# A change to a kernel

A Trainium2 kernel in Tile. Each change is traced through the code before it is run; then its result is given, and at the end why.

## The inputs

The reference program's inputs, by name, type and shape:

~~~text
x: float32 [16, 128, 256]
ctx_512: float32 [16, 128, 128]
itok_BxS2xS_0_7: int32 [16, 128, 128]
L0_attn_W_Q: float32 [16, 256, 64]
L0_attn_b_Q: float32 [16, 64]
L0_attn_W_K: float32 [16, 256, 64]
L0_attn_b_K: float32 [16, 64]
L0_attn_W_V: float32 [16, 256, 64]
L0_attn_b_V: float32 [16, 64]
L0_attn_W_O: float32 [16, 64, 256]
L0_attn_b_O: float32 [256]
L0_xattn_proj_in: float32 [8, 512, 256]
L0_xattn_proj_out: float32 [8, 256, 512]
L0_ffn_router_w: float32 [256, 16]
L0_ffn_wg_r: float32 [16, 256, 64]
L0_ffn_wu_r: float32 [16, 256, 64]
L0_ffn_wd_r: float32 [16, 64, 256]
L0_ffn_wg_s: float32 [2, 256, 128]
L0_ffn_wu_s: float32 [2, 256, 128]
L0_ffn_wd_s: float32 [2, 128, 256]
L1_attn_Wqkv: float32 [256, 768]
L1_attn_Wproj: float32 [256, 256]
L1_attn_bproj: float32 [256]
L1_xattn_Wq: float32 [256, 256]
L1_xattn_bq: float32 [256]
L1_xattn_Wk: float32 [128, 256]
L1_xattn_bk: float32 [256]
L1_xattn_Wv: float32 [128, 256]
L1_xattn_bv: float32 [256]
L1_xattn_Wo: float32 [256, 256]
L1_xattn_bo: float32 [256]
L1_ffn_gate_w: float32 [8, 256]
L1_ffn_gate_b: float32 [8]
L1_ffn_rms_w: float32 [8]
L1_ffn_w1: float32 [8, 256, 512]
L1_ffn_b1: float32 [8, 512]
L1_ffn_w2: float32 [8, 512, 256]
L1_ffn_b2: float32 [8, 256]
~~~

## The kernel

This version passes the check below. Parts that the changes do not touch are left out, as marked.

~~~python
from contextlib import ExitStack, nullcontext
import concourse.bass as bass
import concourse.tile as tile
from concourse import mybir
from concourse.masks import make_identity
from concourse._compat import with_exitstack
F32 = mybir.dt.float32
I32 = mybir.dt.int32
AF = mybir.ActivationFunctionType
ALU = mybir.AluOpType
AX = mybir.AxisListType
P = 128
D = 256
KC = D // P
NB = 16
GB = 4
HB = 2 * GB
TILES = 32
NG = NB // GB
T = GB * P
NH = 16
EPS = 1e-5
EPS_RMS = 2.0 ** -23
@with_exitstack
def kernel_body(ctx: ExitStack, tc: tile.TileContext, a: dict, out: bass.AP):
    nc = tc.nc
    cp = ctx.enter_context(tc.tile_pool(name="const", bufs=1))
    wp = ctx.enter_context(tc.tile_pool(name="dense", bufs=2))
    ap = ctx.enter_context(tc.tile_pool(name="attn", bufs=3))
    xp = ctx.enter_context(tc.tile_pool(name="acts", bufs=NG))
    p2 = ctx.enter_context(tc.tile_pool(name="p2", bufs=2))
    p3 = ctx.enter_context(tc.tile_pool(name="p3", bufs=3))
    p4 = ctx.enter_context(tc.tile_pool(name="p4", bufs=4))
    dp = ctx.enter_context(tc.tile_pool(name="dram", bufs=NG, space=bass.MemoryType.DRAM))
    sp = ctx.enter_context(tc.tile_pool(name="small", bufs=4))
    ps = ctx.enter_context(tc.tile_pool(name="psum", bufs=2, space=bass.MemoryType.PSUM))
    def bank(tag):
        return ps.tile([P, T], F32, tag=tag, name=f"ps{tag}")
    recent = [None]
    def mm(*args, **how):
        recent[0] = nc.tensor.matmul(*args, **how)
        return recent[0]
    def transpose(out_, in_):
        n = in_.shape[0]
        return nc.tensor.transpose(out_, in_, ident[:n, :n])
    def joined(first):
        return nullcontext() if first else tc.high_priority()
    def together(first, *steps):
        for step in steps:
            tc.add_manual_dep(
                first.ins, step.ins.name,
                mybir.DependencyInfo(mybir.DependencyClass.Sync, mybir.DependencyReason.DATA),
                reason="together",
            )
    def load_x(g):
        x = xp.tile([P, GB, D], F32, tag="x", name="x")
        nc.sync.dma_start(
            out=x, in_=a["x"][g * GB:(g + 1) * GB].rearrange("b p d -> p b d")
        )
        return x
    def load_w(tag, size, name, *parts, bufs=None, later=False):
        w = (ap if tag == "attn" else wp).tile([P, size], F32, tag=tag, name=name, bufs=bufs)
        views, at = [], 0
        for part in parts:
            p_, r, c = part.shape
            v = w[:, at:at + r * c].rearrange("p (r c) -> p r c", r=r)
            step = nc.sync.dma_start(out=v, in_=part)
            if later:
                together(step, recent[0])
            views.append(v)
            at += r * c
        return views
    def load_up(name, *parts):
        return load_w("up", 1024, name, *parts, bufs=3)
    def load_down(name, *parts):
        return load_w("down", 14 * P, name, *parts)
    def load_quad(j):
        cols = slice(j * D, (j + 1) * D)
        return load_w(
            "attn", 2048, f"wquad{j}", a["L0_attn_W_Q"][:, :, cols], a["L0_attn_W_K"][:, :, cols],
            a["L0_attn_W_V"][:, :, cols], a["L0_attn_W_O"][:, 2 * j:2 * j + 2, :],
        )
    def load_shared():
        return load_up("wgs", a["L0_ffn_wg_s"], a["L0_ffn_wu_s"]) + load_down(
            "wds", a["L0_ffn_wd_s"]
        )
    xs = [load_x(0)] + [None] * (NG - 1)
    first_quads = [load_quad(j) for j in range(2)]
    ident = cp.tile([P, P], F32, tag="ident", name="ident")
    make_identity(nc, ident)
    ones = cp.tile([P, P], F32, tag="ones", name="ones")
# ... lines 92 to 95 left out
    mhalf = cp.tile([P, GB], F32, tag="mhalf", name="mhalf")
    nc.gpsimd.memset(mhalf, -0.5)
    def keep_where(t, pattern, base, mult, fill):
        nc.gpsimd.affine_select(
            out=t, in_=t, pattern=pattern, compare_op=ALU.is_ge,
            fill=fill, base=base, channel_multiplier=mult,
        )
    def mask(name, fill, width):
        t = cp.tile([P, P], F32, tag=name, name=name)
        nc.gpsimd.memset(t, 3.0e38)
        if width is None:
            keep_where(t, [[-1, P]], 0, 1, fill)
        else:
            keep_where(t, [[-1, P]], width, 1, fill)
            keep_where(t, [[1, P]], width, -1, fill)
        return t
    causal = mask("causal", -100000.0, None)
    band = mask("band", -1000000000.0, 8)
    hm = cp.tile([P, 8], F32, tag="hm", name="hm")
    hm4 = cp.tile([P, 4], F32, tag="hm4", name="hm4")
    even = cp.tile([P, 2], F32, tag="even", name="even")
# ... lines 117 to 119 left out
    nc.vector.tensor_tensor(hm4, hm[:, 0:4], hm[:, 4:8], ALU.add)
    nc.vector.tensor_reduce(even, hm.rearrange("p (r k) -> p k r", k=2), AX.X, ALU.add)
    order = cp.tile([P, GB, 16], F32, tag="order", name="order")
    nc.gpsimd.iota(
# ... lines 124 to 126 left out
    before = cp.tile([P, P], F32, tag="before", name="before")
    nc.gpsimd.memset(before, 1.0)
    keep_where(before, [[1, P]], -1, -1, 0.0)
    def count(name, shape, pattern, rows=0):
        t = cp.tile(shape, F32, tag=name, name=name)
        nc.gpsimd.iota(
            t, pattern=pattern, base=0, channel_multiplier=rows,
            allow_small_or_imprecise_dtypes=True,
        )
        return t
    full = count("full", [P, 16, HB], [[0, 16], [P, HB]])
    numbers = count("numbers", [P, TILES], [[1, TILES]])
    def const(name, shape, src):
        t = cp.tile(shape, F32, tag=name, name=name)
        nc.gpsimd.dma_start(out=t, in_=src)
        return t
    def spread(name):
        n = a[name].shape[1]
        return const("b_" + name, [P, n], a[name].to_broadcast([P, n]))
    bq0 = const("bq0", [P, 8], a["L0_attn_b_Q"])
    bk0 = const("bk0", [P, 8], a["L0_attn_b_K"])
# ... lines 148 to 160 left out
    UNTIL = "until"
    class Stream:
        def __init__(self, gen):
            self.gen, self.at, self.can, self.share, self.over = gen, 0.0, None, 0.0, False
    class Weaver:
        def __init__(self):
            self.now = 0.0
            self.short = []
        def piece(self, t):
# ... lines 170 to 177 left out
            elif isinstance(got, tuple):
                t.at = got[1]
            else:
                self.now += got
                return got
            return 0.0
        def weave(self, main, side=None, us=(1.0, 1.0), last=False):
            main.share = 0.0
            if side is not None:
                side.share = 0.0
            while not main.over or (last and self.short):
                mains = [t for t in (main, side) if t is not None and not t.over]
                free = [t for t in self.short + mains if t.can is None or t.can()]
                assert free, "nothing can go on"
                ready = [t for t in free if t.at <= self.now]
                if ready:
                    t = min(ready, key=lambda t: (t in mains, t.share))
                else:
                    t = min(free, key=lambda t: t.at)
                t.share += self.piece(t) / us[t is side]
                if t.over and t in self.short:
                    self.short.remove(t)
    weaver = Weaver()
    def transposed(x, xT=None):
        if xT is None:
            xT = xp.tile([P, KC, T], F32, tag="xT", name="xT")
        for c in range(KC):
            pt = bank("H")
            for b in range(GB):
                transpose(pt[:, b * P:(b + 1) * P], x[:, b, c * P:(c + 1) * P])
            if c == 0:
                nc.vector.tensor_copy(xT[:, c, :], pt)
            else:
                last = nc.scalar.copy(xT[:, c, :], pt)
        return xT, last
    class Norm:
        def __init__(self, x):
            self.x = x
            self.mv = sp.tile([P, GB, 2], F32, tag="mv", name="mv")
        def bias(self, row):
            nc.gpsimd.tensor_tensor(
                self.x, self.x, row.unsqueeze(1).to_broadcast([P, GB, D]), ALU.add
            )
        def add(self, b, y, scale=None, last=True, later=False):
            r = self.x[:, b, :]
            if scale is None:
                step = nc.vector.tensor_tensor(r, y, r, ALU.add)
            else:
                step = nc.vector.scalar_tensor_tensor(
                    out=r, in0=y, scalar=scale, in1=r, op0=ALU.mult, op1=ALU.add
# ... lines 228 to 230 left out
            if last:
                st = sp.tile([P, 6], F32, tag="st", name="st")
                nc.vector.bn_stats(st, r)
                nc.vector.bn_aggr(self.mv[:, b, :], st)
        def done(self, first=0, n=GB):
            at = slice(first, first + n)
            ve = sp.tile([P, GB], F32, tag="ve", name="ve")
            nc.vector.tensor_scalar(ve[:, at], self.mv[:, at, 1], EPS, None, ALU.add)
            rstd = sp.tile([P, GB], F32, tag="rstd", name="rstd")
            nc.gpsimd.tensor_tensor(rstd[:, at], ve[:, at], mhalf[:, at], ALU.pow)
            for b in range(first, first + n):
                nc.vector.tensor_scalar(
                    self.x[:, b, :], self.x[:, b, :],
                    self.mv[:, b, 0:1], rstd[:, b:b + 1], ALU.subtract, ALU.mult,
                )
    def project(pt, w, cols, xT):
        for c in range(KC):
            mm(pt, lhsT=w[:, c, cols], rhs=xT[:, c, :], start=c == 0, stop=c == KC - 1)
    def load_ctx(g):
        cx = p2.tile([P, GB, P], F32, tag="cx", name="cx", bufs=1)
        nc.sync.dma_start(
            out=cx, in_=a["ctx_512"][g * GB:(g + 1) * GB].rearrange("b k s -> k b s")
        )
        return cx
    def values(xT, w, k):
        v = p3.tile([P, GB, D], F32, tag="v", name="v")
# ... lines 257 to 261 left out
                        pv[:, i, :], lhsT=xT[:, c, (b + i) * P:(b + i + 1) * P],
                        rhs=w[:, c, :], start=c == 0, stop=c == k - 1,
                    )
            nc.vector.tensor_copy(v[:, b:b + 2, :], pv)
            yield 0.86 * k
        return v
    def softmax(s, seen):
        n = 2 * s.shape[2]
        e = p3.tile([P, n, P], F32, tag="p", name="e")
        scores = e.rearrange("p (s h) k -> p s h k", s=2)
        if seen is not None:
            nc.vector.tensor_tensor(
                scores, s, seen.unsqueeze(1).unsqueeze(1).to_broadcast([P, 2, n // 2, P]), ALU.min
            )
            s = scores
        nmax = sp.tile([P, n], F32, tag="nmax", name="nmax")
        nc.vector.tensor_reduce(
            nmax.rearrange("p (s h) -> p s h", s=2), s, AX.X, ALU.max, negate=True
        )
        total = sp.tile([P, n], F32, tag="total", name="total")
        for h in range(n):
            nc.scalar.activation(
                e[:, h, :], s[:, h // (n // 2), h % (n // 2), :],
                AF.Exp, bias=nmax[:, h:h + 1], accum_out=total[:, h:h + 1],
            )
        inv = sp.tile([P, n], F32, tag="inv", name="inv")
        nc.vector.reciprocal(inv, total)
        nc.gpsimd.tensor_tensor(e, e, inv.unsqueeze(2).to_broadcast([P, n, P]), ALU.mult)
        return e
    def weights_T(e):
        pt = bank("O").rearrange("p (h q) -> p h q", h=4)
        for h in range(4):
            transpose(pt[:, h, :], e[:, h, :])
        eT = p4.tile([P, 4, P], F32, tag="pt", name="eT")
        return eT, nc.scalar.copy(eT, pt)
    xTs = [None] * NG
    heads0 = {}
    def attention0(x, g):
        norm = Norm(x)
        norm.bias(bo0)
        def project_quad(g, j):
            wq, wk, wv, wo = first_quads[j] if g == 0 and j < 2 else load_quad(j)
            xT = xTs[g]
            qT = p2.tile([P, 2, T], F32, tag="qT", name="qT")
            kT = p2.tile([P, 2, T], F32, tag="kT", name="kT")
            for i in range(2):
# ... lines 308 to 315 left out
                project(pk, wk, cols, xT)
                nc.scalar.activation(kT[:, i, :], pk, AF.Identity, bias=bk0[:, c:c + 1])
                yield 3.44
            v = yield from values(xT, wv, KC)
            heads0[g, j] = qT, kT, v, wo
        def scores(j, b):
            qT, kT, _, _ = heads0[g, j]
            at = slice(b * P, (b + 1) * P)
            s = ps.tile([P, 2, T], F32, tag="S", name="psS", bufs=1)[:, :, :D].rearrange(
# ... lines 325 to 335 left out
        def output(j, b, zT):
            po = bank("H")[:, :D]
            for i in range(2):
                mm(po, lhsT=zT[:, i, :], rhs=heads0[g, j][3][:, i, :], start=i == 0, stop=i == 1)
            norm.add(b, po, last=j == 3)
        if (g, 0) not in heads0:
            yield from project_quad(g, 0)
        units = [(j, b) for j in range(4) for b in range(GB)]
        e, eT, zT, at = {}, {}, {}, {}
        for n in range(len(units) + 5):
            if n < 16:
                j, b = units[n]
                e[n] = scores(j, b)
                at["e", n] = weaver.now + 9.0
                yield 0.6
            m = n - 2
            if m in e:
                yield UNTIL, at["e", m]
                eT[m], _ = weights_T(e.pop(m))
                at["t", m] = weaver.now + 2.5
                yield 0.5
            m = n - 5
# ... lines 358 to 362 left out
            if m in eT:
# ... lines 364 to 376 left out
                zT[m] = p3.tile([P, 2, P], F32, tag="z", name="zT")
                nc.vector.tensor_tensor(
                    zT[m], pz, bv0[:, 2 * j:2 * j + 2].unsqueeze(2).to_broadcast([P, 2, P]), ALU.add
                )
                at["z", m] = weaver.now + 2.5
                yield 0.6
            if n < 16 and (n < 12 or g + 1 < NG):
                j, b = units[n]
                if b == 0:
                    ahead = project_quad(g, j + 1) if j < 3 else project_quad(g + 1, 0)
                yield next(ahead)
                if b == 3:
                    assert next(ahead, None) is None
        assert not e and not eT and not zT
        norm.done()
    def attention16(x, qT, kT, v, bv, wo, bo, seen):
        norm = Norm(x)
        norm.bias(bo)
        def scores(b, c):
            at = slice(b * P, (b + 1) * P)
            kb = p2.tile([P, 4, P], F32, tag="kb", name="kb")
            nc.gpsimd.tensor_tensor(
                kb, kT[:, c, at].unsqueeze(1).to_broadcast([P, 4, P]),
                hm4.unsqueeze(2).to_broadcast([P, 4, P]), ALU.mult,
            )
            yield UNTIL, weaver.now + 2.0
            s = ps.tile([P, 2, T], F32, tag="S", name="psS", bufs=1)
            for k in range(2):
                rows = slice(64 * k, 64 * k + 64)
                with joined(k == 0):
# ... lines 407 to 409 left out
                    )
            return softmax(s.rearrange("p s (h k) -> p s h k", h=4), seen)
        def weigh(b, c, eT):
            pz = bank("O")[:, :D].rearrange("p (k q) -> p k q", k=2)
# ... lines 414 to 423 left out
            if c == 0:
                zT[b] = p3.tile([P, 2, P], F32, tag="z", name="zT16")
            half_z = p2.tile([P, P], F32, tag="hz", name="hz")
            if bv is None:
                nc.scalar.activation(half_z, pz[:, 0, :], AF.Copy, scale=even[:, 0:1])
            else:
                nc.scalar.activation(
                    half_z, pz[:, 0, :], AF.Identity, scale=even[:, 0:1], bias=bv[:, c:c + 1]
                )
            nc.vector.scalar_tensor_tensor(
# ... lines 434 to 436 left out
        def output(b):
            po = bank("H")[:, :D]
            for k in range(KC):
                mm(po, lhsT=zT[b][:, k, :], rhs=wo[:, k, :], start=k == 0, stop=k == KC - 1)
            norm.add(b, po)
        units = [(b, c) for b in range(GB) for c in range(2)]
        e, eT, zT, at = {}, {}, {}, {}
        for n in range(len(units) + 5):
            if n < 8:
                e[n] = yield from scores(*units[n])
                at["e", n] = weaver.now + 16.0
                yield 1.06
            m = n - 2
            if m in e:
                yield UNTIL, at["e", m]
                got = e.pop(m)
                eT[m] = [weights_T(got[:, 4 * k:4 * k + 4, :]) for k in range(2)]
                at["t", m] = weaver.now + 3.5
                yield 1.0
            m = n - 4
            if ("z", m) in at and units[m][1] == 1:
                yield UNTIL, at["z", m]
                output(units[m][0])
                yield 0.86
            m = n - 3
            if m in eT:
                yield UNTIL, at["t", m]
                weigh(*units[m], eT.pop(m))
                at["z", m] = weaver.now + 3.0
                yield 0.63
        norm.done()
    def queries16(xT, w, bias):
        qT = p2.tile([P, KC, T], F32, tag="qT", name="qT")
        for c in range(KC):
            pq = bank("H")
            project(pq, w, slice(c * P, (c + 1) * P), xT)
            if bias is None:
                nc.vector.tensor_scalar(qT[:, c, :], pq, 0.25, None, ALU.mult)
            else:
                nc.vector.tensor_scalar(
                    qT[:, c, :], pq, bias[:, c:c + 1], 0.25, ALU.add, ALU.mult
                )
            yield 1.72
        return qT
    def attention1(x, xT):
        wqkv, wo = load_w("attn", 2048, "wa1", a["L1_attn_Wqkv"], a["L1_attn_Wproj"])
        qT = yield from queries16(xT, wqkv, None)
        kT = p2.tile([P, KC, T], F32, tag="kT", name="kT")
        for c in range(KC):
            pk = bank("H")
            project(pk, wqkv, slice(D + c * P, D + (c + 1) * P), xT)
            nc.scalar.copy(kT[:, c, :], pk)
            yield 1.72
        v = yield from values(xT, wqkv[:, :, 2 * D:3 * D], KC)
        yield from attention16(x, qT, kT, v, None, wo, bp1, band)
    def cross1(x, xT, g):
        wq, wk, wv, wo = load_w(
            "attn", 2048, "wx1",
            a["L1_xattn_Wq"], a["L1_xattn_Wk"], a["L1_xattn_Wv"], a["L1_xattn_Wo"],
        )
        cx = load_ctx(g)
        pc = bank("H")
        for b in range(GB):
            transpose(pc[:, b * P:(b + 1) * P], cx[:, b, :])
        cT = p2.tile([P, 1, T], F32, tag="it", name="cT", bufs=1)
        nc.vector.tensor_copy(cT[:, 0, :], pc)
        yield 0.5
        qT = yield from queries16(xT, wq, bq1)
        kT = p2.tile([P, KC, T], F32, tag="kT", name="kT")
        for c in range(KC):
            pk = bank("H")
            mm(pk, lhsT=wk[:, 0, c * P:(c + 1) * P], rhs=cT[:, 0, :], start=True, stop=True)
            nc.scalar.activation(kT[:, c, :], pk, AF.Identity, bias=bk1[:, c:c + 1])
            yield 0.86
        v = yield from values(cT, wv, 1)
        yield from attention16(x, qT, kT, v, bv1, wo, bo1, None)
    def accumulate(hidden, down, n, us):
        sums = [bank("M").rearrange("p (b d) -> p b d", b=2) for _ in range(2)]
        acc = [sums[b // 2][:, b % 2, :] for b in range(GB)]
        held = hidden(0)
        yield us
        for i in range(n):
            ahead = hidden(i + 1) if i + 1 < n else None
            yield us
            for b in range(GB):
                step = mm(
                    acc[b], lhsT=held[:, b * P:(b + 1) * P], rhs=down(i),
                    start=i == 0 and b % 2 == 0, stop=i == n - 1, skip_group_check=True,
                )
                if i == 0:
# ... lines 527 to 531 left out
    transposed_by = {}
    def load_blocks(layer, e, g, w):
        if (layer, e) in in_hbm:
            got, = load_down("wb", in_hbm[layer, e])
            return got.rearrange("p s (q d) -> p s q d", q=2)
        raw, = load_w("up", 1024, "raw", w, bufs=3, later=True)
        raw = raw.rearrange("p (q l) (j d) -> p q l j d", l=2, j=2)
        b00, b01, b10, b11 = (raw[:, :, l, j, :] for l in range(2) for j in range(2))
        t = wp.tile([P, 7, 2 * P], F32, tag="down", name="wb0")
        blocks = t.rearrange("p s (q d) -> p s q d", q=2)
        minus = [(4, b01, b00), (5, b11, blocks[:, 4]), (2, blocks[:, 5], b10), (3, b11, b01)]
        for s, one, two in minus:
            step = nc.gpsimd.tensor_tensor(blocks[:, s], one, two, ALU.subtract)
            together(step, *transposed_by[g])
        for s, one in ((0, b00), (1, b10), (6, b11)):
            together(nc.gpsimd.tensor_copy(blocks[:, s], one), *transposed_by[g])
        held = dp.tile([P, 7, 2 * P], F32, tag=f"wb{layer}", name="wbd", bufs=8)
        nc.gpsimd.dma_start(out=held, in_=t)
        in_hbm[layer, e] = held
        return blocks
    def products(load_up_of, blocks_of, hidden, finish):
        acc = p2.tile([P, 7, 2 * P], F32, tag="acc", name="acc", bufs=1)
        up = {0: load_up_of(0)}
        blocks, h, parts = {}, {}, {}
        def sums(e):
            a00, a01, a10, a11 = (
                h[e].rearrange("p (q l) (i t) -> p q l i t", l=2, i=2)[:, :, l, i, :]
                for i in range(2) for l in range(2)
            )
            early = p3.tile([P, 2, 2, 2 * P], F32, tag="cm", name="cm")
            late = p3.tile([P, 2, 2, 2 * P], F32, tag="cm", name="cm")
            s3, s4, s1, s2 = early[:, 0], early[:, 1], late[:, 0], late[:, 1]
            nc.vector.tensor_tensor(s3, a00, a10, ALU.subtract)
            nc.vector.tensor_tensor(s1, a10, a11, ALU.add)
            nc.vector.tensor_tensor(s2, s1, a00, ALU.subtract)
            nc.vector.tensor_tensor(s4, a01, s2, ALU.subtract)
            parts[e] = a00, a01, a11, s3, s1, s2, s4
        def multiply(e, phase):
            pm = bank("M").rearrange("p (s t) -> p s t", s=2)
            slots = range(2 * phase, min(2 * phase + 2, 7))
            for q in range(2):
                for s in slots:
                    step = mm(
                        pm[:, s % 2, :], lhsT=blocks[e][:, s, q, :], rhs=parts[e][s][:, q, :],
                        start=q == 0 and s % 2 == 0, stop=q == 1, skip_group_check=True,
                    )
                    if q == 0:
                        tc.keep_in_program_order(step)
            if (e, phase) == (7, 3):
                return pm[:, 0, :]
            to = acc[:, slots[0]:slots[-1] + 1, :]
            if e == 0:
                nc.vector.tensor_copy(to, pm[:, :len(slots), :])
            else:
                nc.vector.tensor_tensor(to, pm[:, :len(slots), :], to, ALU.add)
        for e in range(9):
            if e < 8:
                blocks[e] = blocks_of(e)
                h[e] = p2.tile([P, 4, T], F32, tag="h", name="h")
            if e > 0:
                sums(e - 1)
            for c in range(4):
                if e < 8:
                    hidden(h[e][:, c, :], up[e], e, c)
                    yield 1.72
                    if c == 1 and e < 7:
                        up[e + 1] = load_up_of(e + 1)
                if e > 0:
                    last = multiply(e - 1, c)
                    yield 1.72 if c < 3 else 0.86
                if e == 8 and c == 2:
                    t = p3.tile([P, 2, 2, 2 * P], F32, tag="cm", name="y")
                    m1, m2, m4, m7, m5, m6, m3 = (acc[:, s, :] for s in range(7))
                    c00, c01, c10, c11 = t[:, 0, 0], t[:, 1, 0], t[:, 0, 1], t[:, 1, 1]
                    nc.vector.tensor_tensor(c11, m1, m6, ALU.add)
                    nc.gpsimd.tensor_tensor(c01, c11, m5, ALU.add)
                    nc.vector.tensor_tensor(c10, c11, m7, ALU.add)
                    nc.vector.tensor_tensor(c11, c10, m5, ALU.add)
                    nc.vector.tensor_tensor(c10, c10, m4, ALU.subtract)
                    nc.gpsimd.tensor_tensor(c01, c01, m3, ALU.add)
                    nc.gpsimd.tensor_tensor(c00, m1, m2, ALU.add)
        nc.vector.tensor_tensor(c01, last, c01, ALU.add)
        finish(t)
    def products_end(t, norm, scale, done):
        yield UNTIL, weaver.now + 2.5
        for i in (1, 0):
            pt = bank("H").rearrange("p (b d) -> p b d", b=2)
            for b in range(2):
                for j in range(2):
                    transpose(pt[:, b, j * P:(j + 1) * P], t[:, j, i, b * P:(b + 1) * P])
            for b in range(2):
                at = 2 * i + b
                norm.add(at, pt[:, b, :], None if scale is None else scale[:, at:at + 1])
            done(norm, 2 * i)
            yield 0.5
    gates_of = {}
    def gates0(g):
        it = p2.tile([P, GB, P], I32, tag="it", name="it", bufs=1)
# ... lines 630 to 632 left out
        cx = load_ctx(g).rearrange("p b s -> p (b s)")
        held = dp.tile([8, T], F32, tag="gates", name="gatesd", bufs=NG)
        for q in range(2):
            chose = []
            for r in range(4):
                t = p4.tile([P, T], F32, tag="cw", name="chose")
                step = nc.vector.scalar_tensor_tensor(
                    out=t, in0=it.rearrange("p b s -> p (b s)"), scalar=float(4 * q + r), in1=cx,
                    op0=ALU.is_equal, op1=ALU.mult,
                )
                together(step, *transposed_by[g])
                chose.append(t)
            yield UNTIL, weaver.now + 3.5
            pg = bank("H")
            for r in range(4):
                mm(
                    pg[32 * r:32 * r + 32, :], lhsT=ones[:, :32], rhs=chose[r],
                    start=True, stop=True,
                )
            sums = p4.tile([P, T], F32, tag="cw", name="sums")
            nc.scalar.copy(sums, pg)
            for r in range(4):
                nc.sync.dma_start(
                    out=held[4 * q + r:4 * q + r + 1, :], in_=sums[32 * r:32 * r + 1, :]
                )
            yield 1.0
        gates_of[g] = held
    def ensemble0(x, xT, g):
        def load(e):
            gt = p2.tile([P, T], F32, tag="sg", name="gt")
            nc.sync.dma_start(out=gt, in_=gates_of[g][e:e + 1, :].to_broadcast([P, T]))
            return load_up(f"we0_{e}", a["L0_xattn_proj_in"][e])[0], gt
        def hidden(h, up, e, c):
            ph = bank("H")
            project(ph, up[0], slice(c * P, (c + 1) * P), xT)
            nc.vector.scalar_tensor_tensor(
                out=h, in0=ph, scalar=0.0, in1=up[1], op0=ALU.max, op1=ALU.mult
            )
        norm = Norm(x)
        yield from products(
            load, lambda e: load_blocks(0, e, g, a["L0_xattn_proj_out"][e]), hidden,
            lambda t: after(
                products_end(t, norm, None, lambda norm, b: norm.done(b, 2)), tail(1, g)
            ),
        )
    def small(tag, n=16, bufs=None):
        return p2.tile([P, GB, n], F32, tag=tag, name=tag, bufs=bufs)
    def narrow(tag):
        return p2.tile([P, GB], F32, tag=tag, name=tag)
    def wide(t, n):
        return t.unsqueeze(2).to_broadcast([P, GB, n])
    routed = {}
    planned = {}
    def route(xT, g):
        pl = bank("H")[:, :GB * 16].rearrange("p (b e) -> p b e", b=GB)
        for b in range(GB):
            for c in range(KC):
                mm(
                    pl[:, b, :], lhsT=xT[:, c, b * P:(b + 1) * P], rhs=rw[:, c, :],
                    start=c == 0, stop=c == KC - 1,
                )
        half = g // 2
        if half not in routed:
            routed[half] = (
                p2.tile([P, 2, HB, 16], F32, tag="r_one", name="r_one", bufs=1),
                p2.tile([P, 2, HB], F32, tag="r_w", name="r_w"),
# ... lines 699 to 701 left out
        nm = narrow("r_nm")
        nc.vector.tensor_reduce(nm, pl, AX.X, ALU.max, negate=True)
        pr = small("r_p", bufs=1)
        nc.vector.tensor_tensor(pr, pl, wide(nm, 16), ALU.add)
        nc.scalar.activation(pr, pr, AF.Exp)
        tot = narrow("r_t")
        nc.vector.tensor_reduce(tot, pr, AX.X, ALU.add)
        nc.vector.reciprocal(tot, tot)
        nc.vector.tensor_tensor(pr, pr, wide(tot, 16), ALU.mult)
        def best(p, k):
            m = narrow(f"r_m{k}")
            nc.vector.tensor_reduce(m, p, AX.X, ALU.max)
            at = small(f"r_at", bufs=1)
            nc.vector.tensor_tensor(at, p, wide(m, 16), ALU.is_equal)
            nc.vector.tensor_tensor(at, at, order, ALU.mult)
            first = narrow(f"r_f{k}")
            nc.vector.tensor_reduce(first, at, AX.X, ALU.min)
            nc.vector.tensor_tensor(ones_of[:, k], at, wide(first, 16), ALU.is_equal)
            return m
# ... lines 721 to 735 left out
    copies = dp.tile([TILES * P, D], F32, tag="copies", name="copies", bufs=1)
    results = dp.tile([TILES * P, D], F32, tag="results", name="results", bufs=1)
    table = dp.tile([16 * P, 4 * P], F32, tag="table", name="table", bufs=1)
    by_expert = table.rearrange("(e p) n -> p e n", p=P)
    def fill_tables():
        yield UNTIL, 80.0
        rows = a["x"].rearrange("b p d -> (b p) d")
        for k in range(TILES // NB):
            nc.sync.dma_start(out=copies[k * NB * P:(k + 1) * NB * P], in_=rows)
            yield UNTIL, weaver.now + 10.0
        to = table.rearrange("(e p) n -> p e n", p=P)
        for c in range(KC):
            for k, w in enumerate(("wg", "wu")):
                nc.sync.dma_start(
                    out=to[:, :, c * P + 64 * k:c * P + 64 * k + 64],
                    in_=a[f"L0_ffn_{w}_r"][:, c, :].rearrange("p (e m) -> p e m", m=64),
                )
                yield UNTIL, weaver.now + 10.0
        to = table.rearrange("(c r k m) n -> r k m c n", r=2, k=2, m=64)
        for r in range(2):
            for k in range(2):
                nc.sync.dma_start(
                    out=to[r, k][:, :, D:2 * D], in_=a["L0_ffn_wd_r"][64 * r:64 * r + 64]
                )
                yield UNTIL, weaver.now + 10.0
    def plan(half):
        one, _ = routed[half]
# ... lines 763 to 771 left out
        def summed(t, length, work):
            step, now = 1, t
            while step < length:
                to = work[0]
                nc.vector.tensor_tensor(
                    to[:, step:], now[:, step:], now[:, :length - step], ALU.add
                )
                nc.vector.tensor_copy(to[:, :step], now[:, :step])
                work, now, step = work[::-1], to, 2 * step
            return now
        work = p4.tile([P, 2, n, 16], F32, tag="cw", name="r_work")
        held = p4.tile([P, 2, n, 16], F32, tag="cw", name="r_slots")
        nc.vector.tensor_copy(held[:, 0], pr[:, 1])
        upto = summed(held[:, 0], n, [work[:, 0], work[:, 1]])
        at = held[:, 1]
        nc.vector.tensor_tensor(at, upto, held[:, 0], ALU.subtract)
        nc.vector.tensor_tensor(at, at, pr[:, 0], ALU.add)
        more = p4.tile([P, 16, HB], F32, tag="cw", name="r_more")
        nc.vector.tensor_tensor(
            more, upto[:, n - 1].unsqueeze(2).to_broadcast([P, 16, HB]), full, ALU.is_gt
        )
        tiles = p2.tile([P, 4, 16], F32, tag="r_tiles", name="r_tiles", bufs=1)
        nc.vector.tensor_reduce(tiles[:, 0], more, AX.X, ALU.add)
        ends = summed(tiles[:, 0], 16, [tiles[:, 1], tiles[:, 2]])
        nc.vector.tensor_tensor(tiles[:, 3], ends, tiles[:, 0], ALU.subtract)
        nc.vector.scalar_tensor_tensor(
            out=at, in0=tiles[:, 3].unsqueeze(1).to_broadcast([P, n, 16]), scalar=float(P),
            in1=at, op0=ALU.mult, op1=ALU.add,
        )
        nc.vector.tensor_tensor(at, at, one, ALU.mult)
        found = p2.tile([P, n + TILES], F32, tag="r_found", name="r_found", bufs=1)
        nc.vector.tensor_reduce(found[:, :n], at, AX.X, ALU.add)
        ended = p4.tile([P, TILES, 16], F32, tag="cw", name="r_ended")
        nc.vector.tensor_tensor(
            ended, ends.unsqueeze(1).to_broadcast([P, TILES, 16]),
            numbers.unsqueeze(2).to_broadcast([P, TILES, 16]), ALU.is_le,
        )
        whose = found[:, n:]
        nc.vector.tensor_reduce(whose, ended, AX.X, ALU.add)
        nc.vector.tensor_scalar(whose, whose, 15.0, None, ALU.min)
        places = p2.tile([P, n + TILES], I32, tag="r_places", name="r_places")
        nc.vector.tensor_copy(places, found)
        sent = []
        for b in range(HB):
            for k in range(2):
# ... lines 817 to 823 left out
                sent.append(step)
                yield UNTIL, weaver.now + 2.0
        planned[half] = places, sent
    def experts0(half):
        groups = (2 * half, 2 * half + 1)
        norms, shared, kept = {}, [], {}
        for g in groups:
            w = {}
            def hidden(i):
                if i == 0:
                    w["g"], w["u"], w["d"] = load_shared()
                cols = slice(i * P, (i + 1) * P)
                pg = bank("H")
                project(pg, w["g"], cols, xTs[g])
                pu = bank("H")
                project(pu, w["u"], cols, xTs[g])
                sg = p2.tile([P, T], F32, tag="sg", name="sg")
                nc.scalar.activation(sg, pg, AF.Tanh, scale=0.5)
                nc.vector.scalar_tensor_tensor(
                    out=sg, in0=sg, scalar=1.0, in1=pg, op0=ALU.add, op1=ALU.mult
                )
                hT = p2.tile([P, T], F32, tag="hT", name="hT")
                shared.append(nc.vector.scalar_tensor_tensor(
                    out=hT, in0=sg, scalar=0.5, in1=pu, op0=ALU.mult, op1=ALU.mult
                ))
                return hT
            acc = yield from accumulate(hidden, lambda i: w["d"][:, i, :], 2, 3.44)
            norms[g] = Norm(xs[g])
            if g == groups[0]:
                kept[g] = p2.tile([P, 7, D], F32, tag="acc", name="kept", bufs=1)
            else:
                kept[g] = wp.tile([P, 7, D], F32, tag="down", name="kept")
# ... lines 856 to 859 left out
        w, rows, xsT, hh, hT, y = {}, {}, {}, {}, {}, {}
        def load_pair(t):
            if t % 2 == 0:
                w[t] = wp.tile([P, 2, 4 * P], F32, tag="up", name="wt", bufs=3)
            else:
                w[t] = p3.tile([P, 2, 4 * P], F32, tag="cm", name="wt")
            for c in range(2):
                j = 2 * HB + 2 * t + c
                steps, (expert,) = nc.values_load_multi_w_load_instructions(
                    places[0:1, j:j + 1], [mybir.EngineType.SP], min_val=0, max_val=15,
                    skip_runtime_bounds_check_because="a count of experts, at most 15",
                )
                if t < 2:
                    together(steps[0], shared[-1])
                nc.sync.dma_start(
                    out=w[t][:, c, :], in_=by_expert[:, bass.ds(expert, 1), :]
                )
        def load_rows(t):
            rows[t // 4] = p2.tile([P, 8, D], F32, tag="h", name="rows")
            for first, n in ((0, 1), (1, 3)) if t == 0 else ((0, 4),):
                at = (t + first) * 2 * P
                step = nc.sync.dma_start(
                    out=rows[t // 4][:, 2 * first:2 * (first + n), :],
                    in_=copies[at:at + n * 2 * P].rearrange("(c p) d -> p c d", p=P),
                )
                together(step, *sent)
        def turn(t):
            pt = bank("H").rearrange("p (c f q) -> p c f q", c=2, f=KC)
            for c in range(2):
                for f in range(KC):
                    transpose(
                        pt[:, c, f, :], rows[t // 4][:, 2 * (t % 4) + c, f * P:(f + 1) * P]
                    )
            xsT[t] = p2.tile([P, 2, KC, P], F32, tag="hT", name="xsT")
            nc.scalar.copy(xsT[t], pt)
        def first(t):
# ... lines 896 to 903 left out
            th, hh[t] = (
                p2.tile([P, 2, 2, 64], F32, tag="sg", name="hh")[:, k] for k in range(2)
# ... lines 906 to 911 left out
        def turn_back(t):
            ph = bank("H")[:, :P]
            transpose(ph, hh.pop(t).rearrange("p c m -> p (c m)"))
            hT[t] = p2.tile([P, P], F32, tag="hz", name="hT2")
            nc.scalar.copy(hT[t], ph)
        def second(t):
            if t % 3 == 0:
                y[t // 3] = wp.tile([P, 6, D], F32, tag="down", name="y")
            for c in range(2):
# ... lines 921 to 928 left out
                if c == 0:
                    nc.scalar.copy(to, py)
                else:
                    nc.vector.tensor_copy(to, py)
            del hT[t]
            if t % 3 == 2 or t == pairs - 1:
                k, at = 2 * (t % 3 + 1), (t - t % 3) * 2 * P
                nc.sync.dma_start(
# ... lines 937 to 942 left out
        for n in range(pairs + 3):
            if n < pairs:
                if n % 4 == 1 and n + 3 < pairs:
                    load_rows(n + 3)
                if n + 2 < pairs:
                    load_pair(n + 2)
                turn(n)
                if n in (1, 2):
                    g = groups[n - 1]
                    for b in range(GB):
                        norms[g].add(b, kept[g][:, b, :], last=False, later=True)
                yield 0.5
            if 0 <= n - 1 < pairs:
# ... lines 956 to 963 left out
        def collect():
            yield UNTIL, weaver.now + 5.0
            _, weights = routed[half]
            for g in groups:
                for b in range(GB):
                    at = (g % 2) * GB + b
                    got = p4.tile([P, 2, D], F32, tag="cw", name="got")
                    for k in range(2):
# ... lines 972 to 975 left out
                        )
                    yield UNTIL, weaver.now + 4.0
                    for k in range(2):
                        norms[g].add(
# ... lines 980 to 984 left out
    def gate1(xT):
# ... lines 986 to 993 left out
        lo = small("g_l", 8)
        nc.vector.tensor_tensor(lo, pl, gb.unsqueeze(1).to_broadcast([P, GB, 8]), ALU.add)
        sq = small("g_s", 8)
        nc.vector.tensor_tensor(sq, lo, lo, ALU.mult)
        ms = narrow("g_ms")
        nc.vector.tensor_reduce(ms, sq, AX.X, ALU.add)
        nc.vector.tensor_scalar(ms, ms, 0.125, EPS_RMS, ALU.mult, ALU.add)
        rs = narrow("g_rs")
        nc.gpsimd.tensor_tensor(rs, ms, mhalf, ALU.pow)
        nc.vector.tensor_tensor(lo, lo, wide(rs, 8), ALU.mult)
        nc.vector.tensor_tensor(
            lo, lo, rms.unsqueeze(1).to_broadcast([P, GB, 8]), ALU.mult
        )
        nm = narrow("g_nm")
        nc.vector.tensor_reduce(nm, lo, AX.X, ALU.max, negate=True)
        nc.vector.tensor_tensor(lo, lo, wide(nm, 8), ALU.add)
        nc.scalar.activation(lo, lo, AF.Exp, scale=2.0)
        g = p2.tile([P, GB], F32, tag="g_g", name="g_g", bufs=4)
        nc.vector.tensor_reduce(g, lo, AX.X, ALU.add)
        nc.vector.reciprocal(g, g)
        den = narrow("g_d")
        nc.vector.tensor_scalar(den, g, 1e-6, None, ALU.add)
        nc.vector.reciprocal(den, den)
        nc.vector.tensor_tensor(g, g, den, ALU.mult)
        return g
    def experts1(x, xT, g, ng):
        def load(e):
            return load_up(f"we1_{e}", a["L1_ffn_w1"][e])[0]
        def hidden(h, up, e, c):
            ph = bank("H")
            project(ph, up, slice(c * P, (c + 1) * P), xT)
            nc.scalar.activation(h, ph, AF.Gelu, bias=b1[:, 4 * e + c:4 * e + c + 1])
        norm = Norm(x)
        for b in range(GB):
            nc.vector.scalar_tensor_tensor(
                out=x[:, b, :], in0=b2sum, scalar=ng[:, b:b + 1], in1=x[:, b, :],
                op0=ALU.mult, op1=ALU.add,
            )
        yield from products(
            load, lambda e: load_blocks(1, e, g, a["L1_ffn_w2"][e]), hidden,
            lambda t: after(products_end(t, norm, ng, lambda norm, b: store(norm, g, b))),
        )
    written = [-1] * NG
    extra = [None] * NG
    def tail(number, g):
        if number >= 0:
            yield UNTIL, weaver.now + 7.0
        xTs[g], last = transposed(xs[g], xTs[g])
        transposed_by[g] = [last]
        yield 0.9
        if number == 0:
            yield from gates0(g)
        elif number in (1, 4):
            yield UNTIL, weaver.now + 2.5
            if number == 4:
                extra[g] = yield from gate1(xTs[g])
            else:
                yield from route(xTs[g], g)
                if written[g ^ 1] == 1:
                    yield from plan(g // 2)
        written[g] = number
    def store(norm, g, b):
        norm.done(b, 2)
        at = g * GB + b
        nc.sync.dma_start(
            out=out[at:at + 2].rearrange("b p d -> p b d"), in_=norm.x[:, b:b + 2, :]
        )
    def after(*gens):
        def both():
            for gen in gens:
                yield from gen
        weaver.short.append(Stream(both()))
    def run(number, g):
        if number == 2:
            yield lambda: g in planned
            yield from experts0(g)
            return
        yield lambda: written[g] == number - 1
        x, xT = xs[g], xTs[g]
        if number == 0:
            yield from attention0(x, g)
        elif number == 1:
            yield from ensemble0(x, xT, g)
        elif number == 3:
            yield from attention1(x, xT)
        elif number == 4:
            yield from cross1(x, xT, g)
        else:
            yield from experts1(x, xT, g, extra[g])
        if number not in (1, 5):
            after(tail(number, g))
    def chain(*layers):
        for layer in layers:
            yield from run(*layer)
    def sum_biases():
        pb = bank("H")[:, :D]
        mm(pb, lhsT=ones[0:8, :], rhs=b2, start=True, stop=True)
        nc.vector.tensor_copy(b2sum, pb)
        yield 0.5
    b2sum = cp.tile([P, D], F32, tag="b2sum", name="b2sum")
    def begin(g):
        if g > 0:
            yield UNTIL, 20.0 * g
            xs[g] = load_x(g)
            yield UNTIL, 20.0 * g + 10.0
        yield from tail(-1, g)
    weaver.short += [Stream(begin(g)) for g in range(NG)]
    dense = Stream(chain(
        (1, 0), (1, 1), (2, 0), (1, 2), (1, 3), (2, 1), (5, 0), (5, 1), (5, 2), (5, 3),
    ))
    weaver.short.append(Stream(fill_tables()))
    weaver.weave(Stream(chain((0, 0), (0, 1))))
    weaver.short.append(Stream(sum_biases()))
    weaver.weave(Stream(chain((0, 2), (0, 3))), dense, (82.0, 170.0))
    weaver.weave(Stream(chain((3, 0), (4, 0))), dense, (68.0, 60.0))
    weaver.weave(Stream(chain((3, 1), (4, 1))), dense, (68.0, 120.0))
    weaver.weave(Stream(chain((3, 2), (4, 2), (3, 3), (4, 3))), dense, (68.0, 110.0))
    weaver.weave(dense, last=True)
def _layouts(inputs):
    import numpy as np
    v = {k: np.asarray(t) for k, t in inputs.items()}
    def chunks(w):
        *lead, k, n = w.shape
        w = w.reshape(*lead, k // P, P, n)
        return np.swapaxes(w, -3, -2)
    def heads(w):
        return np.transpose(w, (1, 0, 2)).reshape(w.shape[1], -1)
    o = {k: v[k] for k in ("x", "ctx_512", "itok_BxS2xS_0_7")}
    for k in ("W_Q", "W_K", "W_V"):
        o[f"L0_attn_{k}"] = chunks(heads(v[f"L0_attn_{k}"]))
    o["L0_attn_W_O"] = chunks(v["L0_attn_W_O"].reshape(-1, D))
    for k in ("b_Q", "b_K"):
        o[f"L0_attn_{k}"] = v[f"L0_attn_{k}"].reshape(8, P).T
    o["L0_attn_b_V"] = v["L0_attn_b_V"].reshape(1, -1)
    o["L0_attn_b_O"] = v["L0_attn_b_O"].reshape(1, -1)
    for k in ("proj_in", "proj_out"):
        o[f"L0_xattn_{k}"] = chunks(np.swapaxes(v[f"L0_xattn_{k}"], 1, 2))
    o["L0_ffn_router_w"] = chunks(v["L0_ffn_router_w"])
    for k in ("wg_r", "wu_r", "wg_s", "wu_s"):
        o[f"L0_ffn_{k}"] = chunks(heads(v[f"L0_ffn_{k}"]))
    for k in ("wd_r", "wd_s"):
        o[f"L0_ffn_{k}"] = chunks(v[f"L0_ffn_{k}"].reshape(-1, D))
    o["L1_attn_Wqkv"] = chunks(v["L1_attn_Wqkv"])
    o["L1_attn_Wproj"] = chunks(v["L1_attn_Wproj"])
    o["L1_attn_bproj"] = v["L1_attn_bproj"].reshape(1, -1)
    for k in ("Wq", "Wk", "Wv"):
        o[f"L1_xattn_{k}"] = chunks(v[f"L1_xattn_{k}"])
    o["L1_xattn_Wo"] = chunks(v["L1_xattn_Wo"])
    for k in ("bq", "bk"):
        o[f"L1_xattn_{k}"] = v[f"L1_xattn_{k}"].reshape(KC, P).T
    for k in ("bv", "bo"):
        o[f"L1_xattn_{k}"] = v[f"L1_xattn_{k}"].reshape(1, -1)
    o["L1_ffn_gate_w"] = chunks(v["L1_ffn_gate_w"].T)
    for k in ("gate_b", "rms_w"):
        o[f"L1_ffn_{k}"] = v[f"L1_ffn_{k}"].reshape(1, -1)
    for k in ("w1", "w2"):
        o[f"L1_ffn_{k}"] = chunks(v[f"L1_ffn_{k}"])
    o["L1_ffn_b1"] = v["L1_ffn_b1"].reshape(32, P).T
    o["L1_ffn_b2"] = v["L1_ffn_b2"]
    return {k: np.ascontiguousarray(t) for k, t in o.items()}
def kernel(**inputs):
    import concourse.bacc as _bacc
    from concourse.bass_utils import run_bass_kernel_spmd as _run
    nc = _bacc.Bacc("TRN2", target_bir_lowering=False, num_devices=1)
    arrays, args = {}, {}
    for name, t in _layouts(inputs).items():
        arrays[f"in_{name}"] = t
        args[name] = nc.dram_tensor(
            f"in_{name}", t.shape, mybir.dt.from_np(t.dtype), kind="ExternalInput"
        ).ap()
    out = nc.dram_tensor("out_0", (NB, P, D), F32, kind="ExternalOutput").ap()
# ... lines 1165 to 1169 left out
~~~

## The check

Each version is built for the chip and then run in the instruction-level simulator with its race detector on. The run must end, and the outputs must be finite and agree with the reference within bounds. A version can fail by a data race, a semaphore race, a deadlock, NaN or inf, wrong values, a read of memory that it has not written, or a refusal by the build. The simulator fills memory that was never written with NaN and refuses most reads of bytes that still belong to an earlier tile. Tile gives a tile its slot at its first write; tiles of one tag take their slots in the order in which the code first writes them, while other ready work may be reordered; a deadlock over slots is found when the kernel is built.

## Change 1, to the kernel above

~~~diff
--- before.py
+++ after.py
@@ -549,7 +549,7 @@
         nc.gpsimd.dma_start(out=held, in_=t)
         in_hbm[layer, e] = held
         return blocks
-    def products(load_up_of, blocks_of, hidden, finish):
+    def products(load_up_of, blocks_of, hidden, finish, between=None):
         acc = p2.tile([P, 7, 2 * P], F32, tag="acc", name="acc", bufs=1)
         up = {0: load_up_of(0)}
         blocks, h, parts = {}, {}, {}
@@ -584,22 +584,28 @@
                 nc.vector.tensor_copy(to, pm[:, :len(slots), :])
             else:
                 nc.vector.tensor_tensor(to, pm[:, :len(slots), :], to, ALU.add)
-        for e in range(9):
-            if e < 8:
-                blocks[e] = blocks_of(e)
-                h[e] = p2.tile([P, 4, T], F32, tag="h", name="h")
-            if e > 0:
-                sums(e - 1)
+        steps = [(0, None), (1, 0), (2, 1), (3, 2), (4, 3), (5, 4), (6, 5), (7, 6), (None, 7)]
+        if between is not None:
+            steps[4:5] = [(None, 3), (4, None)]
+        for new, old in steps:
+            if new is not None:
+                if new == 4 and old is None:
+                    yield from between()
+                    up[4] = load_up_of(4)
+                blocks[new] = blocks_of(new)
+                h[new] = p2.tile([P, 4, T], F32, tag="h", name="h")
+            if old is not None:
+                sums(old)
             for c in range(4):
-                if e < 8:
-                    hidden(h[e][:, c, :], up[e], e, c)
+                if new is not None:
+                    hidden(h[new][:, c, :], up[new], new, c)
                     yield 1.72
-                    if c == 1 and e < 7:
-                        up[e + 1] = load_up_of(e + 1)
-                if e > 0:
-                    last = multiply(e - 1, c)
+                    if c == 1 and new < 7 and (new != 3 or between is None):
+                        up[new + 1] = load_up_of(new + 1)
+                if old is not None:
+                    last = multiply(old, c)
                     yield 1.72 if c < 3 else 0.86
-                if e == 8 and c == 2:
+                if old == 7 and c == 2:
                     t = p3.tile([P, 2, 2, 2 * P], F32, tag="cm", name="y")
                     m1, m2, m4, m7, m5, m6, m3 = (acc[:, s, :] for s in range(7))
                     c00, c01, c10, c11 = t[:, 0, 0], t[:, 1, 0], t[:, 0, 1], t[:, 1, 1]
@@ -657,7 +663,7 @@
                 )
             yield 1.0
         gates_of[g] = held
-    def ensemble0(x, xT, g):
+    def ensemble0(x, xT, g, between):
         def load(e):
             gt = p2.tile([P, T], F32, tag="sg", name="gt")
             nc.sync.dma_start(out=gt, in_=gates_of[g][e:e + 1, :].to_broadcast([P, T]))
@@ -674,6 +680,7 @@
             lambda t: after(
                 products_end(t, norm, None, lambda norm, b: norm.done(b, 2)), tail(1, g)
             ),
+            between,
         )
     def small(tag, n=16, bufs=None):
         return p2.tile([P, GB, n], F32, tag=tag, name=tag, bufs=bufs)
@@ -1016,7 +1023,7 @@
         nc.vector.reciprocal(den, den)
         nc.vector.tensor_tensor(g, g, den, ALU.mult)
         return g
-    def experts1(x, xT, g, ng):
+    def experts1(x, xT, g, ng, between):
         def load(e):
             return load_up(f"we1_{e}", a["L1_ffn_w1"][e])[0]
         def hidden(h, up, e, c):
@@ -1032,6 +1039,7 @@
         yield from products(
             load, lambda e: load_blocks(1, e, g, a["L1_ffn_w2"][e]), hidden,
             lambda t: after(products_end(t, norm, ng, lambda norm, b: store(norm, g, b))),
+            between,
         )
     written = [-1] * NG
     extra = [None] * NG
@@ -1063,7 +1071,8 @@
             for gen in gens:
                 yield from gen
         weaver.short.append(Stream(both()))
-    def run(number, g):
+    def run(number, g, *then):
+        between = (lambda: run(*then)) if then else None
         if number == 2:
             yield lambda: g in planned
             yield from experts0(g)
@@ -1073,13 +1082,13 @@
         if number == 0:
             yield from attention0(x, g)
         elif number == 1:
-            yield from ensemble0(x, xT, g)
+            yield from ensemble0(x, xT, g, between)
         elif number == 3:
             yield from attention1(x, xT)
         elif number == 4:
             yield from cross1(x, xT, g)
         else:
-            yield from experts1(x, xT, g, extra[g])
+            yield from experts1(x, xT, g, extra[g], between)
         if number not in (1, 5):
             after(tail(number, g))
     def chain(*layers):
@@ -1099,15 +1108,15 @@
         yield from tail(-1, g)
     weaver.short += [Stream(begin(g)) for g in range(NG)]
     dense = Stream(chain(
-        (1, 0), (1, 1), (2, 0), (1, 2), (1, 3), (2, 1), (5, 0), (5, 1), (5, 2), (5, 3),
+        (1, 0), (1, 1), (2, 0), (1, 2), (1, 3), (5, 0, 2, 1), (5, 1), (5, 2), (5, 3),
     ))
     weaver.short.append(Stream(fill_tables()))
     weaver.weave(Stream(chain((0, 0), (0, 1))))
     weaver.short.append(Stream(sum_biases()))
     weaver.weave(Stream(chain((0, 2), (0, 3))), dense, (82.0, 170.0))
     weaver.weave(Stream(chain((3, 0), (4, 0))), dense, (68.0, 60.0))
-    weaver.weave(Stream(chain((3, 1), (4, 1))), dense, (68.0, 120.0))
-    weaver.weave(Stream(chain((3, 2), (4, 2), (3, 3), (4, 3))), dense, (68.0, 110.0))
+    weaver.weave(Stream(chain((3, 1), (4, 1))), dense, (68.0, 90.0))
+    weaver.weave(Stream(chain((3, 2), (4, 2), (3, 3), (4, 3))), dense, (68.0, 85.0))
     weaver.weave(dense, last=True)
 def _layouts(inputs):
     import numpy as np
~~~

### Trace

1. The diff, in order.
- `products` gains `between=None`. `acc` (pool p2, tag "acc", `bufs=1`) is still created at its top.
- The loop over `e` becomes a loop over `steps` of (new, old). With `between`, `(4, 3)` is split into `(None, 3), (4, None)`.
- `yield from between()` goes before `blocks[4]`, and `up[4] = load_up_of(4)` moves behind it.
- The test for the final sum becomes `old == 7 and c == 2`.
- `ensemble0`, `experts1` and `run` pass `between` on. `run(number, g, *then)` makes it from `then`.
- The dense chain loses `(2, 1)` as its own layer and gains `(5, 0, 2, 1)`. So `experts0(1)` runs inside `experts1` of group 0.
- Two weave ratios change: 120 to 90 and 110 to 85.
- Shared tags crossed by the nesting: "acc", "h", "hT", "hz", "sg", "cm", "down", "up", and PSUM tags "H" and "M".

2. Loop without `between` (the four `ensemble0` calls, and `experts1` of groups 1 to 3). `steps` has nine entries. First: new 0, old None, so no `sums` and no `multiply`. Middle: (4, 3) gives `blocks[4]`, `h[4]`, `sums(3)`, then hidden and multiply alternating. Last: (None, 7), where c == 2 builds `t` and c == 3 returns `pm[:, 0, :]`. `if (e, phase) == (7, 3)` still uses the argument of `multiply`, which is `old`. Loading ahead: `new != 3 or between is None` is true throughout, so `up[1]` to `up[7]` load as before. This path is the old loop.

3. Argument plumbing. `chain` does `run(*layer)`, so `(5, 0, 2, 1)` gives number 5, g 0, then (2, 1), and `between()` is `run(2, 1)`. That yields `lambda: g in planned` with g = 1, then `experts0(1)`. The other layers carry two values, so `then` is empty and `between` is None. Does `ensemble0` receive the right count of arguments? `yield from ensemble0(x, xT, g, between)` matches its new signature. Correct.

4. Could the host weaver run out of work? `(5, 0)` needs `written[0] == 4`, set by the tail of `cross1(0)`, which is main work in the weave of (3, 0), (4, 0). Layer (3, 0) needs `written[0] == 2`, which belongs to `experts0(0)`, still its own layer before. (3, 2) needs `experts0(1)`, which dense reaches from within (5, 0). `planned[1]` comes from the tail of ensemble group 2 or 3, earlier in dense. There is no cycle in the generators as printed; `piece` is partly left out.

5. Nested loop by hand. Steps (0, None), (1, 0), (2, 1), (3, 2) run. At new 3, c == 1 skips the load of `up[4]`. Then (None, 3): `sums(3)` and four `multiply(3, c)`. After that `h[3]`, `blocks[3]` and the two "cm" tiles of expert 3 have no later reader. Then (4, None): `between()` first, `up[4]` after, `blocks[4]`, `h[4]`, hidden. Then (5, 4) and so on. `up[4]` is defined before `hidden(h[4]...)` reads it. Tags "h", "cm", "up" and "down" are thus drained at the split: `rows` on "h", `wt` on "up" and "cm", and `wds`, `kept`, `y` on "down" all find tiles with no use after the nested call.

6. Is anything of `products` still live across `between()`? `acc` is. It was first written by `nc.vector.tensor_copy(to, pm[:, :len(slots), :])` at e == 0. It is both read and written by `nc.vector.tensor_tensor(to, pm[:, :len(slots), :], to, ALU.add)` for experts 4 to 7, and read by the sums after c == 2 of old 7. All of those are traced after `between()` returns.

7. Does `experts0` take tag "acc" of p2? For `g == groups[0]`: `kept[g] = p2.tile([P, 7, D], F32, tag="acc", name="kept", bufs=1)`. For half 1, groups is (2, 3), so at g = 2 the tile `kept[2]` has the same pool, tag and shape as `acc` ([P, 7, 256] each), and there is one slot. The lines that fill it (856 to 859) are left out, but `norms[g].add(b, kept[g][:, b, :], last=False, later=True)` reads all four b of it in the pair loop at n = 1, before `experts0` ends. So it is written within the nested call.

8. What does that write wait for? A tile's slot is released only when all its accessors are done. `acc` has accessors in experts 4 to 7 of the same `products` call. So `kept[2]`'s first write waits for the last reading of `acc` after `multiply(7, ...)`.

9. Could experts 4 to 7 be scheduled ahead of the waiting `kept[2]`? Other ready work may be reordered, so check what `multiply(4, 0)` needs. It needs a slot of PSUM tag "M", whose pool default is 2. First writes within one tag follow code order. `accumulate` for g = 2 takes `sums = [bank("M") ... for _ in range(2)]`, both slots; the one for g = 3 takes two more; then `multiply(4, 0)` takes its `pm`. The first writes of the g = 3 banks need the g = 2 banks to be released.

10. When are the g = 2 banks released? After their readers. `acc = yield from accumulate(...)` hands the sums to the following code, and `kept[g]` is allocated right there; the hidden lines presumably hold the copy from these sums. That link is not printed, so another chain that does not need it is worth having.

11. Second chain, through printed lines. `blocks[4]` has tag "down" (wp, 2 slots), and so do `wds` of g 2 and 3, `kept[3]`, and every `y`, all earlier in code order. `norms[2].add` at n = 1 reads `kept[2]` and updates `xs[2]`, so it cannot run until `kept[2]` is written. `collect` and `norm` work on `xs[2]` follow it. That alone does not hold a "down" slot. But `norms[g].add` for g = 2 is traced before that for g = 3, both on the vector engine, whose queue is strict FIFO; its place among other work is the scheduler's. So the "down" chain is less tight than the "M" chain of steps 9 and 10. The latter is the firm one: the shared sum must leave PSUM into `kept[2]`, because nothing else printed consumes the result `acc` of `accumulate`, and the read at n = 1 needs it there.

12. Close the cycle: `kept[2]`'s write waits for the release of `acc`; that waits for `multiply(4..7)`; `multiply(4, 0)` waits for an "M" slot behind the g = 3 sums; those wait for the g = 2 sums to be evacuated; that evacuation is `kept[2]`'s write. In the old chain `(2, 1)` ran after `products` of (1, 3) had traced its last use of `acc`, so the slot was free in time. Even without the "M" link, same-tag order would leave `kept` needing a slot whose holder is finished only by later code; that deadlocks only if that later code in turn waits for `kept`.

13. Remaining places, briefly. The ratios 90 and 85 affect only the interleaving. The final `c01` sum reads `t` and `last` as before. `xs[0]` and its norm are not touched by `experts0(1)`, which works on groups 2 and 3.

14. Weighing. The generator order and the drained tags look sound; the tile left out of the draining is `acc`, live across the nested call while `kept` wants its single slot. This does not depend on timing, and slot cycles are found at build, before anything could be simulated. The forecast is a deadlock over slots.

Verdict before the run: it deadlocks (chance of passing: 4 in 100).

### Result

The version deadlocked.

~~~text
DeadlockException: Deadlock detected!
Tile wa1_10841 (needed by I-10842, InstDMACopy from kernel.py::67) is waiting for a slot of tag 'attn' of pool 'attn' (bufs=3); all of that tag's slots are held by wa1_9467, wx1_10226, wx1_8009.
Tile cx_11612 (needed by I-11613, InstDMACopy from kernel.py::251) is waiting for a slot of tag 'cx' (without tag= or offset=, a tile's tag is its name) of pool 'p2' (bufs=1); all of that tag's slots are held by cx_10231.
Tile rows_8659 (needed by I-8660, InstDMACopy from kernel.py::888) is waiting for a slot of tag 'h' of pool 'p2' (bufs=2); all of that tag's slots are held by rows_8435, rows_8472.
Tile kept_8253 (needed by I-8254, InstTensorCopy from kernel.py::864) is waiting for a slot of tag 'acc' of pool 'p2' (bufs=1); all of that tag's slots are held by acc_7322.
Tile psM_8258 (needed by I-8347, InstMatmult from kernel.py::41) is waiting for a slot of tag 'M' of pool 'psum' (bufs=2); all of that tag's slots are held by psM_8156, psM_8157.
Tile xsT_8470 (needed by I-8471, InstTensorCopy from kernel.py::901) is waiting for a slot of tag 'hT' of pool 'p2' (bufs=2); all of that tag's slots are held by hT_8274, hT_8327.
Tile wt_8623 (needed by I-8627, InstDMACopy from kernel.py::881) is waiting for a slot of tag 'up' of pool 'dense' (bufs=3); all of that tag's slots are held by wt_8438, wt_8456, wt_8504.
Tile psO_8839 (needed by I-8840, InstMatmult from kernel.py::41) is waiting for a slot of tag 'O' of pool 'psum' (bufs=2); all of that tag's slots are held by psO_8691, psO_8804.
If the tiles on a line above must be live at the same time, raise bufs= for their tag or give some of them another tag.
  line 1174, in kernel: with tile.TileContext(nc) as tc:
~~~

## Trying a fix

Steps 7, 8 and 12 found it: `kept_8253` waits for the one slot of tag 'acc', held by `acc_7322`; `psM_8258` waits behind `psM_8156` and `psM_8157`. The first `kept` needs a slot drained at the split; tag "h" has two, each large enough.

~~~diff
--- before.py
+++ after.py
@@ -858,5 +858,5 @@
             norms[g] = Norm(xs[g])
             if g == groups[0]:
-                kept[g] = p2.tile([P, 7, D], F32, tag="acc", name="kept", bufs=1)
+                kept[g] = p2.tile([P, 7, D], F32, tag="h", name="kept")
             else:
                 kept[g] = wp.tile([P, 7, D], F32, tag="down", name="kept")
~~~

`h[3]` has its last reader in the `(None, 3)` step, so `kept` gets a slot while `acc` stays live. It needs 7168 of the 8192 bytes, so no space is added. The new risk is `load_rows(4)` at n = 1: `rows[1]` now waits until `kept` or `rows[0]` gives up its slot, and the adds that read `kept` are traced just after. Those need nothing from `rows[1]`. Left-out lines, or a second fault behind this one, remain a smaller risk. Chance of passing: 84 in 100.

The patched version passed the check.

The run confirms that the nesting stands once `kept` leaves the single "acc" slot; it was not run on a chip. The patch cures the fault for the check and keeps `(5, 0, 2, 1)` and both ratios. In both halves it adds a wait: `kept` and `rows[0]` hold the two slots of tag "h", so the load of `rows[1]` waits until one of the two is freed, `kept` after the adds that read it. That those adds need nothing from `rows[1]` rested partly on left-out lines 228 to 230.

## Why change 1 failed

Tile's rules decide it: a slot is freed after all accessors of its tile, and tiles of one tag are first written in the order of the code. Before the change, `(2, 1)` was a layer of its own between two calls of `products`, so no `acc` was half used when `kept` asked for the slot. That order was the protection; nothing in the pool was.

On a chip. The build stops while the instructions are being ordered, so no program exists and nothing reaches a chip.

The trace in hindsight. Steps 7 to 9, closed in 12, decided it. Recounted: nine entries in `steps`, ten after the split; one slot for "acc", two for "M"; groups 2 and 3 for half 1; `kept[2]` read at n = 1. One step is false in part: step 1 lists "hT", "hz" and "sg" among the tags shared across the nesting, but `products` called from `experts1` takes none of them (of its callers only `load` of `ensemble0` takes "sg"). The forecast does not rest on that.

Step 10's evacuation of the first sums into `kept` rested on left-out lines; the InstTensorCopy that needs `kept_8253` fits it. Step 4 rested partly on `piece`, also left out; the failure came in ordering the instructions, so the weaver did finish tracing, and the patched version passed with the same nesting. Step 5's view that "h" is drained at the split fits that pass, since `kept` then took its slot there. Step 9's count of 'M' users did not cover the left-out lines of `first` and `second`. Step 12's variant without the "M" link is not run.

To carry over. When a change nests one phase inside another that still holds live tiles, list every tile the outer phase uses on both sides of the nested call, and check whether the inner phase writes a tile of the same pool and tag with no slot to spare.
